# A two-block network with routed experts, linear attention and gated layers

A Trainium2 kernel in Tile, and a series of changes to it. Each change is traced through the code, then its result is given.

The kernel processes 2,048 tokens as four blocks of 512. The first half runs a normalised q-k-v product, a router with top-two routing and eight experts; the second runs a depthwise convolution, four linear-attention layers, a feed-forward and a gated layer followed by three plain ones. Python generators, advanced in turns by `interleaved`, set the order in which the code writes the instructions of the four blocks; after the experts each block starts one turn behind the one before. TensorE writes one-bank `ps` tiles, ScalarE, VectorE and GpSimd work on the tiles in SBUF, and the framework adds every semaphore from the recorded accesses. Pools with a fixed number of buffers per tag hold the tiles, and the pools `once`, `experts` and `tmp` are closed by `first.close()` before `tmp1` takes over their space.

## The inputs

The reference program's inputs, by name, type and shape:

~~~text
L0_attn_x: float32 [8, 256, 128]
L0_attn_W_q: float32 [128, 128]
L0_attn_W_k: float32 [128, 128]
L0_attn_W_v: float32 [128, 128]
L0_ffn_Wr1: float32 [128, 64]
L0_ffn_br1: float32 [64]
L0_ffn_ln_scale: float32 [64]
L0_ffn_ln_bias: float32 [64]
L0_ffn_Wr2: float32 [64, 8]
L0_ffn_br2: float32 [8]
L0_ffn_W1: float32 [8, 128, 1024]
L0_ffn_b1: float32 [8, 1024]
L0_ffn_W2: float32 [8, 512, 128]
L0_ffn_b2: float32 [8, 128]
L1_attn_conv1_w: float32 [512, 1, 5]
L1_attn_conv1_b: float32 [512]
L1_attn_conv2_w: float32 [128, 4, 5]
L1_attn_conv2_b: float32 [128]
L1_attn_ln0_g: float32 [128]
L1_attn_ln0_b: float32 [128]
L1_attn_Wq: float32 [4, 128, 128]
L1_attn_bq: float32 [4, 128]
L1_attn_Wk: float32 [4, 128, 128]
L1_attn_bk: float32 [4, 128]
L1_attn_Wv: float32 [4, 128, 128]
L1_attn_bv: float32 [4, 128]
L1_attn_lnA_g: float32 [4, 128]
L1_attn_lnA_b: float32 [4, 128]
L1_attn_W1: float32 [128, 512]
L1_attn_b1: float32 [512]
L1_attn_W2: float32 [512, 128]
L1_attn_b2: float32 [128]
L1_attn_ln2_g: float32 [128]
L1_attn_ln2_b: float32 [128]
L1_ffn_w1_w: float32 [512, 128]
L1_ffn_w1_s: float32 [512]
L1_ffn_w2_w: float32 [512, 128]
L1_ffn_w2_s: float32 [512]
L1_ffn_h1_w: float32 [512, 512]
L1_ffn_h1_s: float32 [512]
L1_ffn_h2_w: float32 [512, 512]
L1_ffn_h2_s: float32 [512]
L1_ffn_w3_w: float32 [128, 512]
L1_ffn_w3_s: float32 [128]
~~~

## The kernel

This version passes the check below.

~~~python
from contextlib import ExitStack
import numpy as np
import concourse.bass as bass
import concourse.tile as tile
from concourse import mybir
from concourse._compat import with_exitstack
from concourse.masks import make_identity
F32 = mybir.dt.float32
I32 = mybir.dt.int32
AF = mybir.ActivationFunctionType
ALU = mybir.AluOpType
AX = mybir.AxisListType
PSUM = bass.MemoryType.PSUM
P = 128
B, N, D = 8, 256, 128
T = B * N
NB = 4
TB = T // NB
NT = TB // P
BB = TB // N
E, F = 8, 512
FC = F // P
R = 64
L, NH = 4, 16
HD = D // NH
J, KW = 4, 5
PADN = N + KW - 1
_COLS = [
    ("b1", E * 2 * FC), ("b2", E), ("conv1_w", J * KW), ("conv1_b", J), ("conv2_w", J * KW), ("conv2_b", 1),
    ("bq", L), ("fb1", FC), ("fb2", 1), ("w1_s", FC), ("w2_s", FC), ("h1_s", FC), ("h2_s", FC), ("w3_s", 1),
]
_ROWS = [
    ("br1", R), ("br2", E), ("ln0_g", D), ("ln0_b", D), ("lnA_g", L * D), ("lnA_b", L * D),
    ("bkv", L * 2 * D), ("ln2_g", D), ("ln2_b", D),
]
_TABS = [
    ("cosT", N), ("sinT", N), ("cos", N // P * D), ("ssin", N // P * D), ("rot", D), ("heads", D), ("head", NH), ("rev", E),
]
def _offsets(spec):
    at, found = 0, {}
    for name, n in spec:
        found[name] = (at, at + n)
        at += n
    return found, at
COLS, N_COLS = _offsets(_COLS)
ROWS, N_ROWS = _offsets(_ROWS)
TABS, N_TABS = _offsets(_TABS)
def _tables():
    inv = np.float32(1.0) / np.float32(10000.0) ** (np.arange(0, D, 2, dtype=np.float32) / np.float32(D))
    freqs = np.repeat(np.arange(N, dtype=np.float32)[:, None] * inv[None, :], 2, axis=-1).astype(np.float32)
    cos, sin = np.cos(freqs), np.sin(freqs)
    ssin = sin * np.where(np.arange(D) % 2 == 0, -1.0, 1.0).astype(np.float32)
    rot = np.zeros((D, D), np.float32)
    even = np.arange(0, D, 2)
    rot[even + 1, even] = -1.0
    rot[even, even + 1] = 1.0
    head = (np.arange(D)[:, None] // HD == np.arange(NH)[None, :]).astype(np.float32)
    heads = np.repeat(head, HD, axis=1) / np.float32(N)
    def by_token(a):
        return a.reshape(N // P, P, D).transpose(1, 0, 2).reshape(P, -1)
    parts = {
        "cosT": cos.T, "sinT": sin.T, "cos": by_token(cos), "ssin": by_token(ssin), "rot": rot, "heads": heads,
        "head": head, "rev": np.tile(np.arange(E, 0, -1, dtype=np.float32), (P, 1)),
    }
    tabs = np.concatenate([parts[n] for n, _ in _TABS], axis=1).astype(np.float32)
    sel = np.zeros((E, E, P), np.float32)
    sel[np.arange(E), np.arange(E), :] = 1.0
    return np.ascontiguousarray(tabs), sel
@with_exitstack
def tile_network(ctx: ExitStack, tc: tile.TileContext, a: dict, out: bass.AP):
    nc = tc.nc
    const = ctx.enter_context(tc.tile_pool(name="const", bufs=1))
    stream = ctx.enter_context(tc.tile_pool(name="stream", bufs=12))
    feat = ctx.enter_context(tc.tile_pool(name="feat", bufs=8))
    hidp = ctx.enter_context(tc.tile_pool(name="hid", bufs=5))
    small = ctx.enter_context(tc.tile_pool(name="small", bufs=6))
    psp = ctx.enter_context(tc.tile_pool(name="ps", bufs=8, space=PSUM))
    first = ctx.enter_context(ExitStack())
    once = first.enter_context(tc.tile_pool(name="once", bufs=1))
    expp = first.enter_context(tc.tile_pool(name="experts", bufs=2))
    tmpp = first.enter_context(tc.tile_pool(name="tmp", bufs=10))
    def res():
        return stream.tile([P, NT, D], F32, tag="res", name="res")
    def featT():
        return feat.tile([P, TB], F32, tag="featT", name="featT")
    def hidden():
        return hidp.tile([P, J * BB * PADN], F32, tag="hid", name="hid")
    def tmp():
        return tmpp.tile([P, TB], F32, tag="tmp", name="tmp")
    def ps():
        return psp.tile([P, TB], F32, tag="ps", name="ps")
    def by_tile(ap, n=NT):
        return ap.rearrange("p (i d) -> p i d", i=n)
    def load(shape, src, tag, pool=const):
        t = pool.tile(shape, F32, tag=tag, name=tag)
        nc.gpsimd.dma_start(out=t, in_=src)
        return t
    def interleaved(chains, apart=0):
        chains = list(chains)
        results, going = [None] * len(chains), list(range(len(chains)))
        turn = 0
        while going:
            turn += 1
            for i in list(going):
                if turn <= i * apart:
                    continue
                try:
                    next(chains[i])
                except StopIteration as end:
                    results[i] = end.value
                    going.remove(i)
        return results
    ident = const.tile([P, P], F32, tag="ident", name="ident")
    make_identity(nc, ident)
    xs = []
    for blk in range(NB):
        x = res()
        nc.sync.dma_start(
            out=x, in_=a["x"][blk * TB : (blk + 1) * TB, :].rearrange("(i p) d -> p i d", p=P)
        )
        xs.append(x)
    wqkv = load([P, 3 * D], a["wqkv"], "wqkv", once)
    wr1 = load([P, R], a["Wr1"], "wr1", once)
    wr2 = load([R, E], a["Wr2"], "wr2", once)
    lnr = load([R, 2], a["lnr"], "lnr", once)
    cols = load([P, N_COLS], a["cols"], "cols")
    rows = load([P, N_ROWS], a["rows"].partition_broadcast(P), "rows")
    sel = load([E, E, P], a["sel"], "sel", once)
    tabs = load([P, N_TABS], a["tabs"], "tabs")
    experts = {}
    def load_expert(e):
        w1 = expp.tile([P, 2 * F], F32, tag="w1", name="w1")
        w2 = expp.tile([P, FC, D], F32, tag="w2", name="w2")
        nc.sync.dma_start(out=w1, in_=a["W1"][e])
        nc.sync.dma_start(out=w2, in_=a["W2"][e].rearrange("(c p) d -> p c d", p=P))
        experts[e] = (w1, w2)
    for e in range(2):
        load_expert(e)
    wq = load([P, L, D], a["Wq"].rearrange("l d c -> d l c"), "wq")
    wkv = const.tile([P, L, 2, D], F32, tag="wkv", name="wkv")
    nc.gpsimd.dma_start(out=wkv[:, :, 0, :], in_=a["Wk"].rearrange("l d c -> d l c"))
    nc.gpsimd.dma_start(out=wkv[:, :, 1, :], in_=a["Wv"].rearrange("l d c -> d l c"))
    fw1 = load([P, F], a["fW1"], "fw1")
    fw2 = load([P, FC, D], a["fW2"].rearrange("(c p) d -> p c d", p=P), "fw2")
    g1 = load([P, F], a["w1T"], "g1")
    g2 = load([P, F], a["w2T"], "g2")
    gh1 = load([P, FC, F], a["h1T"].rearrange("(c p) o -> p c o", p=P), "gh1")
    gh2 = load([P, FC, F], a["h2T"].rearrange("(c p) o -> p c o", p=P), "gh2")
    g3 = load([P, FC, D], a["w3T"].rearrange("(c p) o -> p c o", p=P), "g3")
    ones = const.tile([P, P], F32, tag="ones", name="ones")
    nc.gpsimd.memset(ones, 1.0 / N)
    def col(name, i=0):
        at = COLS[name][0] + i
        return cols[:, at : at + 1]
    def row(name, i=0, n=None):
        at, end = ROWS[name]
        n = n or end - at
        return rows[:, at + i * n : at + (i + 1) * n]
    def tab(name):
        return tabs[:, TABS[name][0] : TABS[name][1]]
    diag = const.tile([P, J * KW, P], F32, tag="diag", name="diag")
    for i in range(J * KW):
        nc.gpsimd.tensor_scalar_mul(diag[:, i, :], ident, col("conv1_w", i))
    def rsqrt(src, n, op, scalar):
        v = small.tile([P, n], F32, tag=f"rs_v{n}", name="rs_v")
        nc.vector.tensor_scalar(v, src, scalar, None, op)
        half = small.tile([P, n], I32, tag=f"rs_i{n}", name="rs_i")
        nc.vector.tensor_single_scalar(half, v.bitcast(I32), 1, ALU.logical_shift_right)
        y = small.tile([P, n], F32, tag=f"rs_y{n}", name="rs_y")
        nc.vector.tensor_scalar(y.bitcast(I32), half, -1.0, float(0x5F3759DF), ALU.mult, ALU.add)
        nc.vector.tensor_scalar(v, v, -0.5, None, ALU.mult)
        t = small.tile([P, n], F32, tag=f"rs_t{n}", name="rs_t")
        for _ in range(3):
            nc.vector.tensor_mul(t, y, v)
            nc.vector.tensor_mul(t, t, y)
            nc.vector.scalar_tensor_tensor(y, t, 1.5, y, ALU.add, ALU.mult)
        return y
    def layernorm(dst, src, eps, g=None, b=None):
        width = src.shape[-1]
        stats = small.tile([P, NT, 6], F32, tag="stats", name="stats")
        mv = small.tile([P, NT, 2], F32, tag="mv", name="mv")
        for i in range(NT):
            nc.vector.bn_stats(stats[:, i, :], src[:, i, :])
            nc.vector.bn_aggr(mv[:, i, :], stats[:, i, :])
        rstd = rsqrt(mv[:, :, 1], NT, ALU.add, eps)
        for i in range(NT):
            nc.vector.tensor_scalar(
                dst[:, i, :], src[:, i, :], mv[:, i, 0:1], rstd[:, i : i + 1], ALU.subtract, ALU.mult
            )
        if g is not None:
            shape = [P, NT, width]
            nc.vector.tensor_mul(dst, dst, g.unsqueeze(1).to_broadcast(shape))
            nc.gpsimd.tensor_add(dst, dst, b.unsqueeze(1).to_broadcast(shape))
    def transposed(src):
        p = ps()
        for i in range(NT):
            nc.tensor.transpose(p[:, i * P : (i + 1) * P], src[:, i, :], ident)
        return p
    def to_feat(src):
        p = transposed(src)
        t = featT()
        nc.scalar.copy(t, p)
        return t
    def to_tokens(srcT):
        p = ps()
        for i in range(NT):
            nc.tensor.transpose(p[:, i * P : (i + 1) * P], srcT[:, i * P : (i + 1) * P], ident)
        return by_tile(p)
    def dense(w, src, n_in=1):
        p = ps()
        for c in range(n_in):
            nc.tensor.matmul(p, lhsT=w(c), rhs=src(c), start=(c == 0), stop=(c == n_in - 1))
        return p
    def attention0(x):
        xT = to_feat(x)
        yield
        qkv = hidden()[:, : NT * 3 * D].rearrange("p (i s d) -> p i s d", i=NT, s=3)
        sums = small.tile([P, NT, 2], F32, tag="sums", name="sums")
        for i in range(NT):
            p = ps()
            nc.tensor.matmul(p[:, : 3 * D], lhsT=xT[:, i * P : (i + 1) * P], rhs=wqkv, start=True, stop=True)
            nc.scalar.copy(qkv[:, i].rearrange("p s d -> p (s d)"), p[:, : 3 * D])
        yield
        sq = once.tile([P, NT, 2, D], F32, tag="sq", name="sq", bufs=2)
        for i in range(NT):
            nc.vector.tensor_mul(sq[:, i], qkv[:, i, 0:2, :], qkv[:, i, 0:2, :])
        nc.vector.tensor_reduce(sums, sq, AX.X, ALU.add)
        rn = rsqrt(sums.rearrange("p i s -> p (i s)"), 2 * NT, ALU.max, 1e-24)
        yield
        kv = by_tile(tmp())
        for i in range(NT):
            nc.vector.scalar_tensor_tensor(
                kv[:, i, :], qkv[:, i, 1, :], rn[:, 2 * i + 1 : 2 * i + 2], qkv[:, i, 2, :], ALU.mult, ALU.mult
            )
        feats = ps()
        tiles = NT // BB
        for b in range(BB):
            for i in range(tiles):
                nc.tensor.matmul(
                    feats[:, b * D : (b + 1) * D], lhsT=ones, rhs=kv[:, b * tiles + i, :],
                    start=(i == 0), stop=(i == tiles - 1),
                )
        yield
        s = by_tile(tmp())
        for i in range(NT):
            b = i // tiles
            nc.vector.scalar_tensor_tensor(
                s[:, i, :], qkv[:, i, 0, :], rn[:, 2 * i : 2 * i + 1], feats[:, b * D : (b + 1) * D], ALU.mult, ALU.mult
            )
        nc.vector.tensor_add(s, s, x)
        y = res()
        layernorm(y, s, 1e-5)
        return y
    xs = interleaved(attention0(x) for x in xs)
    logits = once.tile([P, NB * NT, E], F32, tag="logits", name="logits")
    xTs = [to_feat(x) for x in xs]
    def router(blk):
        p = ps()[:, : NT * R].rearrange("p (i r) -> p i r", i=NT)
        for i in range(NT):
            nc.tensor.matmul(p[:, i, :], lhsT=xTs[blk][:, i * P : (i + 1) * P], rhs=wr1, start=True, stop=True)
        h = tmp()[:, : NT * R].rearrange("p (i r) -> p i r", i=NT)
        nc.vector.tensor_add(h, p, row("br1").unsqueeze(1).to_broadcast([P, NT, R]))
        yield
        hn = tmp()[:, : NT * R].rearrange("p (i r) -> p i r", i=NT)
        layernorm(hn, h, 1e-6)
        yield
        pT = ps()
        for i in range(NT):
            nc.tensor.transpose(pT[:R, i * P : (i + 1) * P], hn[:, i, :], ident)
        hT = tmp()
        nc.scalar.activation(hT[:R, :], pT[:R, :], AF.Gelu_apprx_tanh, bias=lnr[:, 1:2], scale=lnr[:, 0:1])
        yield
        pl = ps()[:, : NT * E].rearrange("p (i e) -> p i e", i=NT)
        for i in range(NT):
            nc.tensor.matmul(pl[:, i, :], lhsT=hT[:R, i * P : (i + 1) * P], rhs=wr2, start=True, stop=True)
        nc.vector.tensor_add(
            logits[:, blk * NT : (blk + 1) * NT, :], pl, row("br2").unsqueeze(1).to_broadcast([P, NT, E])
        )
    interleaved(router(blk) for blk in range(NB))
    NTT = NB * NT
    wide = [P, NTT, E]
    def every(name):
        return once.tile(wide, F32, tag=name, name=name)
    def each(name):
        return once.tile([P, NTT], F32, tag=name, name=name)
    def spread(v):
        return v.unsqueeze(2).to_broadcast(wide)
    probs, key, top1, top2, rest = every("probs"), every("key"), every("top1"), every("top2"), every("rest")
    m0, m1, m2, km, den = each("m0"), each("m1"), each("m2"), each("km"), each("den")
    rev = tab("rev").unsqueeze(1).to_broadcast(wide)
    nc.vector.tensor_reduce(m0, logits, AX.X, ALU.max)
    nc.vector.tensor_sub(probs, logits, spread(m0))
    nc.scalar.activation(probs, probs, AF.Exp)
    nc.vector.tensor_reduce(den, probs, AX.X, ALU.add)
    nc.vector.reciprocal(den, den)
    nc.vector.tensor_mul(probs, probs, spread(den))
    def top(dst, best, src):
        nc.vector.tensor_reduce(best, src, AX.X, ALU.max)
        nc.vector.tensor_tensor(key, src, spread(best), ALU.is_equal)
        nc.vector.tensor_mul(key, key, rev)
        nc.vector.tensor_reduce(km, key, AX.X, ALU.max)
        nc.vector.tensor_tensor(dst, key, spread(km), ALU.is_equal)
    top(top1, m1, probs)
    nc.vector.scalar_tensor_tensor(rest, top1, -2.0, probs, ALU.mult, ALU.add)
    top(top2, m2, rest)
    nc.vector.tensor_add(den, m1, m2)
    nc.vector.reciprocal(den, den)
    nc.vector.tensor_mul(m1, m1, den)
    nc.vector.tensor_mul(m2, m2, den)
    nc.vector.tensor_mul(top1, top1, spread(m1))
    nc.vector.tensor_mul(top2, top2, spread(m2))
    nc.vector.tensor_add(top1, top1, top2)
    accs = [featT() for _ in range(NB)]
    def expert_in(e, blk):
        w1, _ = experts[e]
        g = hidden()[:, : FC * TB].rearrange("p (c t) -> p c t", c=FC)
        for c in range(FC):
            p2 = dense(lambda _: w1[:, F + c * P : F + (c + 1) * P], lambda _: xTs[blk])
            p1 = dense(lambda _: w1[:, c * P : (c + 1) * P], lambda _: xTs[blk])
            gl = tmp()
            nc.scalar.activation(gl, p2, AF.Gelu_apprx_tanh, bias=col("b1", e * 2 * FC + FC + c))
            nc.vector.scalar_tensor_tensor(g[:, c, :], p1, col("b1", e * 2 * FC + c), gl, ALU.add, ALU.mult)
        return g
    def expert_out(e, blk, g):
        _, w2 = experts[e]
        mp = dense(lambda _: sel[:, e, :], lambda _: maskT[:, blk, :])
        m = tmp()
        nc.scalar.copy(m, mp)
        y = dense(lambda c: w2[:, c, :], lambda c: g[:, c, :], FC)
        if e == 0:
            nc.vector.scalar_tensor_tensor(accs[blk], y, col("b2", e), m, ALU.add, ALU.mult)
        else:
            ym = tmp()
            nc.vector.scalar_tensor_tensor(ym, y, col("b2", e), m, ALU.add, ALU.mult)
            nc.vector.tensor_add(accs[blk], accs[blk], ym)
    maskT = once.tile([E, NB, TB], F32, tag="maskT", name="maskT")
    def transpose_mask(blk):
        p = ps()
        for i in range(NT):
            nc.tensor.transpose(p[:E, i * P : (i + 1) * P], top1[:, blk * NT + i, :], ident)
        nc.vector.tensor_copy(maskT[:, blk, :], p[:E, :])
    pending = []
    for e in range(E):
        if e > 0 and e + 1 < E:
            load_expert(e + 1)
        for blk in range(NB):
            pending.append((e, blk, expert_in(e, blk)))
            if len(pending) > 2:
                done = pending.pop(0)
                if done[0] == 0:
                    transpose_mask(done[1])
                expert_out(*done)
    for step in pending:
        expert_out(*step)
    def finish_experts(blk):
        s = by_tile(tmp())
        nc.vector.tensor_add(s, to_tokens(accs[blk]), xs[blk])
        yield
        y = res()
        layernorm(y, s, 1e-5)
        yield
        return y
    first.close()
    tmpp = ctx.enter_context(tc.tile_pool(name="tmp1", bufs=24))
    def conv(x):
        xp = tmpp.tile([P, BB, PADN], F32, tag="xp", name="xp", bufs=4)
        h1 = hidden().rearrange("p (j b n) -> p j b n", j=J, b=BB)
        for t in (xp, h1):
            nc.gpsimd.memset(t[..., 0:2], 0.0)
            nc.gpsimd.memset(t[..., N + 2 : N + 4], 0.0)
        nc.scalar.copy(xp[:, :, 2 : N + 2], transposed(x).rearrange("p (b n) -> p b n", b=BB))
        for j in range(J):
            p = ps()
            for k in range(KW):
                nc.tensor.matmul(
                    p, lhsT=diag[:, j * KW + k, :], rhs=xp[:, :, k : k + N], start=(k == 0), stop=(k == KW - 1)
                )
            nc.scalar.activation(
                h1[:, j, :, 2 : N + 2], p.rearrange("p (b n) -> p b n", b=BB), AF.Gelu, bias=col("conv1_b", j)
            )
            yield
        acc = tmp()
        ab = acc.rearrange("p (b n) -> p b n", b=BB)
        for j in range(J):
            for k in range(KW):
                src, w = h1[:, j, :, k : k + N], col("conv2_w", j * KW + k)
                if j == k == 0:
                    nc.vector.tensor_scalar(ab, src, w, col("conv2_b"), ALU.mult, ALU.add)
                else:
                    nc.vector.scalar_tensor_tensor(ab, src, w, ab, ALU.mult, ALU.add)
            yield
        s = by_tile(tmp())
        nc.vector.tensor_add(s, to_tokens(acc), x)
        h = res()
        layernorm(h, s, 1e-12, row("ln0_g"), row("ln0_b"))
        return h
    tiles = NT // BB
    per_batch = [P, BB, N]
    def linear_attention(l, h):
        hT = to_feat(h)
        yield
        q = tmp()
        nc.scalar.activation(q, dense(lambda _: wq[:, l, :], lambda _: hT), AF.Gelu, bias=col("bq", l))
        nc.gpsimd.tensor_scalar_add(q, q, 0.21)
        kv = hidden()[:, : NT * 2 * D].rearrange("p (i s d) -> p i s d", i=NT, s=2)
        bkv = row("bkv", l, 2 * D).unsqueeze(1).to_broadcast([P, 2, 2 * D])
        for i in range(0, NT, 2):
            p = ps()
            for n in range(2):
                nc.tensor.matmul(
                    p[:, n * 2 * D : (n + 1) * 2 * D], lhsT=hT[:, (i + n) * P : (i + n + 1) * P],
                    rhs=wkv[:, l].rearrange("p s d -> p (s d)"), start=True, stop=True,
                )
            nc.vector.tensor_add(
                kv[:, i : i + 2].rearrange("p i s d -> p i (s d)"), p.rearrange("p (i c) -> p i c", i=2), bkv
            )
        yield
        qr, qs = tmp(), tmp()
        cosT = tab("cosT").unsqueeze(1).to_broadcast(per_batch)
        sinT = tab("sinT").unsqueeze(1).to_broadcast(per_batch)
        nc.gpsimd.tensor_mul(qr.rearrange("p (b n) -> p b n", b=BB), q.rearrange("p (b n) -> p b n", b=BB), cosT)
        nc.vector.tensor_mul(
            qs.rearrange("p (b n) -> p b n", b=BB),
            dense(lambda _: tab("rot"), lambda _: q).rearrange("p (b n) -> p b n", b=BB),
            sinT,
        )
        nc.vector.tensor_add(qr, qr, qs)
        yield
        k = tmp()
        nc.scalar.activation(by_tile(k), kv[:, :, 0, :], AF.Gelu)
        kr, ks = tmp(), tmp()
        kb = k.rearrange("p (b n) -> p b n", b=BB)
        cos = tab("cos").unsqueeze(1).to_broadcast(per_batch)
        nc.vector.scalar_tensor_tensor(kr.rearrange("p (b n) -> p b n", b=BB), kb, 0.21, cos, ALU.add, ALU.mult)
        pairs = k.rearrange("p (b n two) -> p b n two", b=BB, two=2)
        outs = ks.rearrange("p (b n two) -> p b n two", b=BB, two=2)
        ssin = tab("ssin").rearrange("p (n two) -> p n two", two=2)
        for side in range(2):
            nc.vector.scalar_tensor_tensor(
                outs[:, :, :, side], pairs[:, :, :, 1 - side], 0.21,
                ssin[:, :, side].unsqueeze(1).to_broadcast([P, BB, N // 2]), ALU.add, ALU.mult,
            )
        nc.gpsimd.tensor_add(kr, kr, ks)
        yield
        pm, pkv = ps(), ps()
        for b in range(BB):
            for i in range(tiles):
                t = b * tiles + i
                nc.tensor.matmul(
                    pm[:, b : b + 1], lhsT=k[:, t * P : (t + 1) * P], rhs=ones[:, 0:1],
                    start=(i == 0), stop=(i == tiles - 1),
                )
        for b in range(BB):
            for i in range(tiles):
                t = b * tiles + i
                nc.tensor.matmul(
                    pkv[:, b * D : (b + 1) * D], lhsT=kr[:, t * P : (t + 1) * P], rhs=kv[:, t, 1, :],
                    start=(i == 0), stop=(i == tiles - 1),
                )
        mean = small.tile([P, BB], F32, tag="mean", name="mean")
        nc.vector.tensor_scalar_add(mean, pm[:, :BB], 0.21)
        means = small.tile([P, BB, NH], F32, tag="means", name="means")
        for b in range(BB):
            nc.vector.tensor_scalar_mul(means[:, b, :], tab("head"), mean[:, b : b + 1])
        kvh = tmpp.tile([P, BB, D], F32, tag="kvh", name="kvh", bufs=4)
        nc.vector.tensor_mul(
            kvh, pkv[:, : BB * D].rearrange("p (b d) -> p b d", b=BB),
            tab("heads").unsqueeze(1).to_broadcast([P, BB, D]),
        )
        yield
        po, pd = ps(), ps()
        for i in range(NT):
            nc.tensor.matmul(
                pd[:, i * NH : (i + 1) * NH], lhsT=q[:, i * P : (i + 1) * P], rhs=means[:, i // tiles, :],
                start=True, stop=True,
            )
        for i in range(NT):
            nc.tensor.matmul(
                po[:, i * P : (i + 1) * P], lhsT=qr[:, i * P : (i + 1) * P], rhs=kvh[:, i // tiles, :],
                start=True, stop=True,
            )
        yield
        z = small.tile([P, NT * NH], F32, tag="z", name="z")
        nc.vector.tensor_scalar_add(z, pd[:, : NT * NH], 1e-6)
        nc.vector.reciprocal(z, z)
        s = tmp()
        nc.vector.tensor_mul(
            s.rearrange("p (h d) -> p h d", d=HD), po.rearrange("p (h d) -> p h d", d=HD),
            z.unsqueeze(2).to_broadcast([P, NT * NH, HD]),
        )
        s = by_tile(s)
        nc.vector.tensor_add(s, s, h)
        yield
        y = res()
        layernorm(y, s, 1e-12, row("lnA_g", l, D), row("lnA_b", l, D))
        return y
    def ffn(h, x):
        hT = to_feat(h)
        f = hidden()[:, : FC * TB].rearrange("p (c t) -> p c t", c=FC)
        for c in range(FC):
            p = dense(lambda _: fw1[:, c * P : (c + 1) * P], lambda _: hT)
            nc.scalar.activation(f[:, c, :], p, AF.Gelu, bias=col("fb1", c))
        yield
        p = dense(lambda c: fw2[:, c, :], lambda c: f[:, c, :], FC)
        o = tmp()
        nc.scalar.activation(o, p, AF.Identity, bias=col("fb2"))
        s = by_tile(tmp())
        nc.vector.tensor_add(s, to_tokens(o), h)
        yield
        n = by_tile(tmp())
        layernorm(n, s, 1e-12, row("ln2_g"), row("ln2_b"))
        nc.vector.tensor_add(n, n, x)
        yield
        y = res()
        layernorm(y, n, 1e-5)
        return y
    def gated(x):
        xT = to_feat(x)
        h = hidden()[:, : FC * TB].rearrange("p (c t) -> p c t", c=FC)
        for c in range(FC):
            p1 = dense(lambda _: g1[:, c * P : (c + 1) * P], lambda _: xT)
            p2 = dense(lambda _: g2[:, c * P : (c + 1) * P], lambda _: xT)
            t = tmp()
            nc.scalar.activation(t, p1, AF.Silu, scale=col("w1_s", c))
            nc.vector.scalar_tensor_tensor(h[:, c, :], p2, col("w2_s", c), t, ALU.mult, ALU.mult)
        return h
    def deeper(h, w, scale):
        o = hidden()[:, : FC * TB].rearrange("p (c t) -> p c t", c=FC)
        for c in range(FC):
            p = dense(lambda i: w[:, i, c * P : (c + 1) * P], lambda i: h[:, i, :], FC)
            nc.scalar.activation(o[:, c, :], p, AF.Gelu, scale=col(scale, c))
        return o
    def last(blk, x):
        h = gated(x)
        h = deeper(h, gh1, "h1_s")
        h = deeper(h, gh2, "h2_s")
        o = tmp()
        nc.scalar.activation(o, dense(lambda c: g3[:, c, :], lambda c: h[:, c, :], FC), AF.Copy, scale=col("w3_s"))
        s = by_tile(tmp())
        nc.vector.tensor_add(s, to_tokens(o), x)
        y = res()
        layernorm(y, s, 1e-5)
        nc.sync.dma_start(
            out=out[blk * TB : (blk + 1) * TB, :].rearrange("(i p) d -> p i d", p=P), in_=y
        )
    def rest_of_block(blk):
        x = yield from finish_experts(blk)
        h = yield from conv(x)
        yield
        for l in range(L):
            h = yield from linear_attention(l, h)
            yield
        x = yield from ffn(h, x)
        last(blk, x)
    interleaved((rest_of_block(blk) for blk in range(NB)), apart=1)
def _laid_out(v):
    def by_col(x):
        return x.reshape(-1, P).T
    cols = {
        "b1": by_col(v["L0_ffn_b1"]), "b2": by_col(v["L0_ffn_b2"]),
        "conv1_w": v["L1_attn_conv1_w"].reshape(P, J * KW), "conv1_b": v["L1_attn_conv1_b"].reshape(P, J),
        "conv2_w": v["L1_attn_conv2_w"].reshape(P, J * KW), "conv2_b": v["L1_attn_conv2_b"].reshape(P, 1),
        "bq": by_col(v["L1_attn_bq"]), "fb1": by_col(v["L1_attn_b1"]), "fb2": by_col(v["L1_attn_b2"]),
        "w1_s": by_col(v["L1_ffn_w1_s"]), "w2_s": by_col(v["L1_ffn_w2_s"]), "h1_s": by_col(v["L1_ffn_h1_s"]),
        "h2_s": by_col(v["L1_ffn_h2_s"]), "w3_s": by_col(v["L1_ffn_w3_s"]),
    }
    rows = {
        "br1": v["L0_ffn_br1"], "br2": v["L0_ffn_br2"], "ln0_g": v["L1_attn_ln0_g"], "ln0_b": v["L1_attn_ln0_b"],
        "lnA_g": v["L1_attn_lnA_g"], "lnA_b": v["L1_attn_lnA_b"],
        "bkv": np.concatenate([v["L1_attn_bk"], v["L1_attn_bv"]], axis=1),
        "ln2_g": v["L1_attn_ln2_g"], "ln2_b": v["L1_attn_ln2_b"],
    }
    tabs, sel = _tables()
    return {
        "x": v["L0_attn_x"].reshape(T, D),
        "wqkv": np.concatenate([v["L0_attn_W_q"].T, v["L0_attn_W_k"].T, v["L0_attn_W_v"].T], axis=1),
        "Wr1": v["L0_ffn_Wr1"], "Wr2": v["L0_ffn_Wr2"],
        "lnr": np.stack([v["L0_ffn_ln_scale"], v["L0_ffn_ln_bias"]], axis=1),
        "cols": np.concatenate([cols[n] for n, _ in _COLS], axis=1),
        "rows": np.concatenate([rows[n].reshape(-1) for n, _ in _ROWS]),
        "sel": sel, "tabs": tabs,
        "W1": v["L0_ffn_W1"], "W2": v["L0_ffn_W2"],
        "Wq": v["L1_attn_Wq"], "Wk": v["L1_attn_Wk"], "Wv": v["L1_attn_Wv"],
        "fW1": v["L1_attn_W1"], "fW2": v["L1_attn_W2"],
        "w1T": v["L1_ffn_w1_w"].T, "w2T": v["L1_ffn_w2_w"].T, "h1T": v["L1_ffn_h1_w"].T,
        "h2T": v["L1_ffn_h2_w"].T, "w3T": v["L1_ffn_w3_w"].T,
    }
def kernel(**inputs):
    import concourse.bacc as _bacc
    from concourse.bass_utils import run_bass_kernel_spmd as _run
    nc = _bacc.Bacc("TRN2", target_bir_lowering=False, num_devices=1)
    arrays, aps = {}, {}
    for name, x in _laid_out({n: np.asarray(x) for n, x in inputs.items()}).items():
        x = np.ascontiguousarray(x)
        arrays[f"in_{name}_dram"] = x
        aps[name] = nc.dram_tensor(f"in_{name}_dram", x.shape, mybir.dt.from_np(x.dtype), kind="ExternalInput").ap()
    out = nc.dram_tensor("out_0_dram", (T, D), F32, kind="ExternalOutput").ap()
    with tile.TileContext(nc) as tc:
        tile_network(tc, aps, out)
    r = _run(nc, [arrays], core_ids=[0])
    return r.results[0]["out_0_dram"].reshape(B, N, D)
~~~

## The check

Each version is built for the chip and then run in the instruction-level simulator with its race detector on. The run must end, and the outputs must be finite and agree with the reference within bounds. A version can fail by a data race (a PSUM bank conflict among them), a semaphore race, a deadlock, NaN or inf, wrong values, a read of memory that it has not written, or a refusal by the build. The simulator fills memory that was never written with NaN and refuses most reads of bytes that still belong to an earlier tile. Tile gives a tile its slot at its first write; tiles of one tag take their slots in the order in which the code first writes them, while other ready work may be reordered; a deadlock over slots is found when the kernel is built.

## Change 1, to the kernel above

~~~diff
--- before.py
+++ after.py
@@ -358,10 +358,10 @@
         yield
         y = res()
         layernorm(y, s, 1e-5)
-        yield
         return y
+    xs = interleaved(finish_experts(blk) for blk in range(NB))
     first.close()
-    tmpp = ctx.enter_context(tc.tile_pool(name="tmp1", bufs=24))
+    tmpp = ctx.enter_context(tc.tile_pool(name="tmp1", bufs=28))
     def conv(x):
         xp = tmpp.tile([P, BB, PADN], F32, tag="xp", name="xp", bufs=4)
         h1 = hidden().rearrange("p (j b n) -> p j b n", j=J, b=BB)
@@ -394,6 +394,7 @@
         h = res()
         layernorm(h, s, 1e-12, row("ln0_g"), row("ln0_b"))
         return h
+    hs = interleaved(conv(x) for x in xs)
     tiles = NT // BB
     per_batch = [P, BB, N]
     def linear_attention(l, h):
~~~

The change runs `finish_experts` for all blocks before `first.close()` and `conv` for all blocks right after its definition, drops one `yield`, and gives `tmp1` 28 buffers, leaving `rest_of_block` as it was. Two things are to be checked: whether `rest_of_block` leaves each `accs[blk]` added and normalised into its block exactly once, and whether `tmp1` at 28 buffers fits in SBUF beside `hid` at five.

`finish_experts(blk)` adds `to_tokens(accs[blk])` to `xs[blk]` and normalises the sum into `y`. The new line rebinds `xs` to these results, and `rest_of_block` still begins with `x = yield from finish_experts(blk)`, whose closure sees the rebound `xs`. Each `accs[blk]` is therefore added and normalised twice, and nothing reads `hs`. That gives wrong values, but only a run can show them, and SBUF is laid out in the build.

Per partition, with tiles padded to 32 bytes, the pools that stay open take 60,352 bytes for `const`, 24,576 for `stream`, 16,384 for `feat`, 5 × 8,320 = 41,600 for `hid` and 4,992 for `small`: 147,904. `tmp1` now needs 28 × 2,048 for `tmp`, 4 × 2,080 for `xp` and 4 × 1,024 for `kvh`: 69,760.

The total is 217,664 bytes. The Trainium skill's page "SBUF — State Buffer" leaves about 208 KiB, 212,992 bytes, after the DMA-descriptor scratch. `tmp1` does not fit, so the build stops before the double addition can be computed.

Verdict: the build refuses it.

Result: the version was refused by the build.

~~~text
ValueError: Not enough space for pool "tmp1" with 68.125 kb per partition, max_allocated=0 in MemoryType.SB. There was 63.40625 kb per partition left
  Pool allocated at kernel.py:364
  line 600, in kernel: tile_network(tc, aps, out)
~~~

## Change 2, to the kernel above

~~~diff
--- before.py
+++ after.py
@@ -276,13 +276,14 @@
         nc.vector.tensor_add(
             logits[:, blk * NT : (blk + 1) * NT, :], pl, row("br2").unsqueeze(1).to_broadcast([P, NT, E])
         )
-    interleaved(router(blk) for blk in range(NB))
+    for blk in range(NB):
+        router(blk)
     NTT = NB * NT
     wide = [P, NTT, E]
     def every(name):
-        return once.tile(wide, F32, tag=name, name=name)
+        return const.tile(wide, F32, tag=name, name=name)
     def each(name):
-        return once.tile([P, NTT], F32, tag=name, name=name)
+        return const.tile([P, NTT], F32, tag=name, name=name)
     def spread(v):
         return v.unsqueeze(2).to_broadcast(wide)
     probs, key, top1, top2, rest = every("probs"), every("key"), every("top1"), every("top2"), every("rest")
@@ -310,7 +311,13 @@
     nc.vector.tensor_mul(top1, top1, spread(m1))
     nc.vector.tensor_mul(top2, top2, spread(m2))
     nc.vector.tensor_add(top1, top1, top2)
-    accs = [featT() for _ in range(NB)]
+    maskT = const.tile([E, NB, TB], F32, tag="maskT", name="maskT")
+    for blk in range(NB):
+        p = ps()
+        for i in range(NT):
+            nc.tensor.transpose(p[:E, i * P : (i + 1) * P], top1[:, blk * NT + i, :], ident)
+        nc.vector.tensor_copy(maskT[:, blk, :], p[:E, :])
+    accs = [const.tile([P, TB], F32, tag=f"acc{blk}", name=f"acc{blk}") for blk in range(NB)]
     def expert_in(e, blk):
         w1, _ = experts[e]
         g = hidden()[:, : FC * TB].rearrange("p (c t) -> p c t", c=FC)
@@ -333,25 +340,16 @@
             ym = tmp()
             nc.vector.scalar_tensor_tensor(ym, y, col("b2", e), m, ALU.add, ALU.mult)
             nc.vector.tensor_add(accs[blk], accs[blk], ym)
-    maskT = once.tile([E, NB, TB], F32, tag="maskT", name="maskT")
-    def transpose_mask(blk):
-        p = ps()
-        for i in range(NT):
-            nc.tensor.transpose(p[:E, i * P : (i + 1) * P], top1[:, blk * NT + i, :], ident)
-        nc.vector.tensor_copy(maskT[:, blk, :], p[:E, :])
-    pending = []
+    pending = None
     for e in range(E):
-        if e > 0 and e + 1 < E:
-            load_expert(e + 1)
+        if e + 2 < E:
+            load_expert(e + 2)
         for blk in range(NB):
-            pending.append((e, blk, expert_in(e, blk)))
-            if len(pending) > 2:
-                done = pending.pop(0)
-                if done[0] == 0:
-                    transpose_mask(done[1])
-                expert_out(*done)
-    for step in pending:
-        expert_out(*step)
+            g = expert_in(e, blk)
+            if pending is not None:
+                expert_out(*pending)
+            pending = (e, blk, g)
+    expert_out(*pending)
     def finish_experts(blk):
         s = by_tile(tmp())
         nc.vector.tensor_add(s, to_tokens(accs[blk]), xs[blk])
~~~

The change calls `router(blk)` in a plain loop, moves the routing tiles, `maskT` and `accs` to `const`, builds `maskT` before the experts, and alters expert prefetch and `pending` depth. Two things are to be checked: whether the body of `router` executes so that `logits` is written before `m0` is reduced from it, and whether the enlarged `const` fits in SBUF beside `tmp1`.

`router` still contains three `yield` statements, so each `router(blk)` in the plain loop only creates a generator, and nothing advances it. No instruction of its body is emitted, and `nc.vector.tensor_reduce(m0, logits, AX.X, ALU.max)` reads a tile that was never written. The pools are laid out in the build.

`const` gains 5 × 512 bytes from `every`, 5 × 64 from `each`, 8,192 for `maskT` and 4 × 2,048 for `accs`, growing from 60,352 to 79,616. With `stream`, `feat`, five `hid` and `small`, 167,168 bytes are held. `once` keeps `wqkv`, `wr1`, `wr2`, `lnr`, `sel`, two `sq` and `logits`, 14,656; `experts` takes 2 × 6,144. That makes 194,112.

`tmp` then asks for 10 × 2,048, reaching 214,592. The Trainium skill's page "SBUF — State Buffer" gives about 208 KiB, 212,992 bytes. `tmp1`, 61,568 on top of 167,168, fits no better, but `tmp` is opened before it, so the refusal falls on `tmp`.

Verdict: the build refuses it.

Result: the version was refused by the build.

~~~text
ValueError: Not enough space for pool "tmp" with 20 kb per partition, max_allocated=0 in MemoryType.SB. There was 18.28125 kb per partition left
  Pool allocated at kernel.py:81
  line 597, in kernel: tile_network(tc, aps, out)
~~~

## Change 3, to the kernel above

~~~diff
--- before.py
+++ after.py
@@ -72,7 +72,7 @@
     const = ctx.enter_context(tc.tile_pool(name="const", bufs=1))
     stream = ctx.enter_context(tc.tile_pool(name="stream", bufs=12))
     feat = ctx.enter_context(tc.tile_pool(name="feat", bufs=8))
-    hidp = ctx.enter_context(tc.tile_pool(name="hid", bufs=5))
+    hidp = ctx.enter_context(tc.tile_pool(name="hid", bufs=4))
     small = ctx.enter_context(tc.tile_pool(name="small", bufs=6))
     psp = ctx.enter_context(tc.tile_pool(name="ps", bufs=8, space=PSUM))
     first = ctx.enter_context(ExitStack())
@@ -95,15 +95,11 @@
         t = pool.tile(shape, F32, tag=tag, name=tag)
         nc.gpsimd.dma_start(out=t, in_=src)
         return t
-    def interleaved(chains, apart=0):
+    def interleaved(chains):
         chains = list(chains)
         results, going = [None] * len(chains), list(range(len(chains)))
-        turn = 0
         while going:
-            turn += 1
             for i in list(going):
-                if turn <= i * apart:
-                    continue
                 try:
                     next(chains[i])
                 except StopIteration as end:
@@ -310,7 +306,7 @@
     nc.vector.tensor_mul(top1, top1, spread(m1))
     nc.vector.tensor_mul(top2, top2, spread(m2))
     nc.vector.tensor_add(top1, top1, top2)
-    accs = [featT() for _ in range(NB)]
+    accs = [once.tile([P, TB], F32, tag=f"acc{blk}", name=f"acc{blk}") for blk in range(NB)]
     def expert_in(e, blk):
         w1, _ = experts[e]
         g = hidden()[:, : FC * TB].rearrange("p (c t) -> p c t", c=FC)
@@ -358,10 +354,10 @@
         yield
         y = res()
         layernorm(y, s, 1e-5)
-        yield
         return y
+    xs = interleaved(finish_experts(blk) for blk in range(NB))
     first.close()
-    tmpp = ctx.enter_context(tc.tile_pool(name="tmp1", bufs=24))
+    tmpp = ctx.enter_context(tc.tile_pool(name="tmp1", bufs=28))
     def conv(x):
         xp = tmpp.tile([P, BB, PADN], F32, tag="xp", name="xp", bufs=4)
         h1 = hidden().rearrange("p (j b n) -> p j b n", j=J, b=BB)
@@ -394,6 +390,7 @@
         h = res()
         layernorm(h, s, 1e-12, row("ln0_g"), row("ln0_b"))
         return h
+    hs = interleaved(conv(x) for x in xs)
     tiles = NT // BB
     per_batch = [P, BB, N]
     def linear_attention(l, h):
@@ -494,6 +491,8 @@
         y = res()
         layernorm(y, s, 1e-12, row("lnA_g", l, D), row("lnA_b", l, D))
         return y
+    for l in range(L):
+        hs = interleaved(linear_attention(l, h) for h in hs)
     def ffn(h, x):
         hT = to_feat(h)
         f = hidden()[:, : FC * TB].rearrange("p (c t) -> p c t", c=FC)
@@ -514,6 +513,7 @@
         y = res()
         layernorm(y, n, 1e-5)
         return y
+    xs = interleaved(ffn(h, x) for h, x in zip(hs, xs))
     def gated(x):
         xT = to_feat(x)
         h = hidden()[:, : FC * TB].rearrange("p (c t) -> p c t", c=FC)
@@ -530,29 +530,19 @@
             p = dense(lambda i: w[:, i, c * P : (c + 1) * P], lambda i: h[:, i, :], FC)
             nc.scalar.activation(o[:, c, :], p, AF.Gelu, scale=col(scale, c))
         return o
-    def last(blk, x):
-        h = gated(x)
+    for blk in range(NB):
+        h = gated(xs[blk])
         h = deeper(h, gh1, "h1_s")
         h = deeper(h, gh2, "h2_s")
         o = tmp()
         nc.scalar.activation(o, dense(lambda c: g3[:, c, :], lambda c: h[:, c, :], FC), AF.Copy, scale=col("w3_s"))
         s = by_tile(tmp())
-        nc.vector.tensor_add(s, to_tokens(o), x)
+        nc.vector.tensor_add(s, to_tokens(o), xs[blk])
         y = res()
         layernorm(y, s, 1e-5)
         nc.sync.dma_start(
             out=out[blk * TB : (blk + 1) * TB, :].rearrange("(i p) d -> p i d", p=P), in_=y
         )
-    def rest_of_block(blk):
-        x = yield from finish_experts(blk)
-        h = yield from conv(x)
-        yield
-        for l in range(L):
-            h = yield from linear_attention(l, h)
-            yield
-        x = yield from ffn(h, x)
-        last(blk, x)
-    interleaved((rest_of_block(blk) for blk in range(NB)), apart=1)
 def _laid_out(v):
     def by_col(x):
         return x.reshape(-1, P).T
~~~

The change replaces the staggered `rest_of_block` chains with phases that all blocks pass through together, with `hid` at four, `accs` in `once` and `tmp1` at 28. Two things are to be checked: whether no phase needs more than four live `hid` tiles at once, and whether four chains of `linear_attention` in step stay within 28 `tmp` and eight `ps` buffers.

`attention0` holds one `qkv` per chain: four `hid` tiles. `pending` holds two `g` while `expert_in` writes the next: three. `conv` keeps one `h1` per chain, `linear_attention` one `kv`, `ffn` one `f`: four each. The last loop holds the input and output of `deeper`: two. `interleaved` exhausts its chains before the next phase is written, so these counts do not add up. At four slots, the earliest unfinished instruction in code order always finds one.

In `linear_attention` each chain holds `q`, `qr`, `k` and `kr` after its fourth turn, and `ks` ends with `nc.gpsimd.tensor_add(kr, kr, ks)` in that turn: 4 × 4 + 1 = 17 of 28 `tmp`. Of this generator's `ps` tiles only `po` and `pd` cross a `yield`: 4 × 2 = 8, every bank, and the next turn reads them without asking for another.

`finish_experts` reads `accs` before `first.close()`. The peak is 139,584 bytes plus 69,760 for `tmp1`, 209,344, below the 209,472 of the kernel above.

Verdict: it passes the check.

Result: the version passed the check.

## Change 4, to the kernel above

~~~diff
--- before.py
+++ after.py
@@ -462,12 +462,11 @@
         means = small.tile([P, BB, NH], F32, tag="means", name="means")
         for b in range(BB):
             nc.vector.tensor_scalar_mul(means[:, b, :], tab("head"), mean[:, b : b + 1])
-        kvh = tmpp.tile([P, BB, D], F32, tag="kvh", name="kvh", bufs=4)
+        kvh = tmpp.tile([P, BB, D], F32, tag="kvh", name="kvh", bufs=3)
         nc.vector.tensor_mul(
             kvh, pkv[:, : BB * D].rearrange("p (b d) -> p b d", b=BB),
             tab("heads").unsqueeze(1).to_broadcast([P, BB, D]),
         )
-        yield
         po, pd = ps(), ps()
         for i in range(NT):
             nc.tensor.matmul(
@@ -479,7 +478,6 @@
                 po[:, i * P : (i + 1) * P], lhsT=qr[:, i * P : (i + 1) * P], rhs=kvh[:, i // tiles, :],
                 start=True, stop=True,
             )
-        yield
         z = small.tile([P, NT * NH], F32, tag="z", name="z")
         nc.vector.tensor_scalar_add(z, pd[:, : NT * NH], 1e-6)
         nc.vector.reciprocal(z, z)
@@ -490,7 +488,6 @@
         )
         s = by_tile(s)
         nc.vector.tensor_add(s, s, h)
-        yield
         y = res()
         layernorm(y, s, 1e-12, row("lnA_g", l, D), row("lnA_b", l, D))
         return y
~~~

The change removes the last three `yield` statements of `linear_attention`, so its tail runs in one turn, and lowers `kvh` from four buffers to three. Two things are to be checked: whether each `kvh` tile's readers can finish before a later chain's first write needs its slot, and whether `pm`, `pkv`, `po` and `pd` of one turn fit the eight `ps` buffers.

No `yield` now stands between the write of `kvh` and the matmuls with `rhs=kvh[:, i // tiles, :]`. A layer takes five turns and `apart=1` sets the four chains one turn apart, so only one chain is in this tail in any turn. In code order each `kvh` has had its last reader before the next is written. For its slot a fourth `kvh` waits only for the first one's `po` matmuls, which read `qr` and a written `kvh` and depend on nothing later. Three slots suffice.

Each `ps` tile is 512 fp32, one bank of eight. Within the tail, `mean` reads `pm` and the `kvh` write reads `pkv` before `pd` and `po` are first written; `z` and `s` read those in the same turn. The turn uses four tiles, two live at once, and none crosses a `yield`.

Across a `yield` a chain holds at most `q`, `qr`, `k` and `kr`, sixteen of 24 `tmp` for four chains. Each chain's instructions and `start` flags are unchanged, and `tmp1` shrinks by 1,024 bytes.

Verdict: it passes the check.

Result: the version passed the check.

## Change 5, on top of change 3

~~~diff
--- before.py
+++ after.py
@@ -217,7 +217,7 @@
             nc.tensor.matmul(p[:, : 3 * D], lhsT=xT[:, i * P : (i + 1) * P], rhs=wqkv, start=True, stop=True)
             nc.scalar.copy(qkv[:, i].rearrange("p s d -> p (s d)"), p[:, : 3 * D])
         yield
-        sq = once.tile([P, NT, 2, D], F32, tag="sq", name="sq", bufs=2)
+        sq = hidden()[:, : NT * 2 * D].rearrange("p (i s d) -> p i s d", i=NT, s=2)
         for i in range(NT):
             nc.vector.tensor_mul(sq[:, i], qkv[:, i, 0:2, :], qkv[:, i, 0:2, :])
         nc.vector.tensor_reduce(sums, sq, AX.X, ALU.add)
@@ -459,7 +459,7 @@
         means = small.tile([P, BB, NH], F32, tag="means", name="means")
         for b in range(BB):
             nc.vector.tensor_scalar_mul(means[:, b, :], tab("head"), mean[:, b : b + 1])
-        kvh = tmpp.tile([P, BB, D], F32, tag="kvh", name="kvh", bufs=4)
+        kvh = tmpp.tile([P, BB, D], F32, tag="kvh", name="kvh", bufs=3)
         nc.vector.tensor_mul(
             kvh, pkv[:, : BB * D].rearrange("p (b d) -> p b d", b=BB),
             tab("heads").unsqueeze(1).to_broadcast([P, BB, D]),
~~~

The change takes `sq` in `attention0` from `hidden()` instead of its own two-buffer tag in `once`, and lowers `kvh` from four buffers to three. Two things are to be checked: whether a `hid` slot can come free for `sq` while the four chains' `qkv` tiles are live, and whether the fourth chain's `kvh` can get a slot from the first chain's `po` matmuls.

In the second turn of `attention0` each of the four chains writes its `qkv`; in the third turn the first chain asks for `sq` from the same tag. The version it starts from gives `hid` four buffers, so `sq` is the fifth tile for four slots. A `qkv` is last read in the fifth turn, by the operation that scales `qkv[:, i, 0, :]` with `rn`. `rn` comes from `sums`, and `nc.vector.tensor_reduce(sums, sq, AX.X, ALU.add)` reads that chain's `sq`.

So the first `sq` waits for a `qkv` to be released. The first chain's `qkv` waits for that same `sq`; the other three wait for their own `sq`, which are sixth, seventh and eighth in the tag's order, behind the first. No slot ever comes free. The third expert's `w1` and `w2` also wait, since the readers of the first two experts come after the attention.

The fourth `kvh` waits for the first chain's `po`. That needs a bank, and only the fourth `pkv` and the first `pd` need hold one of eight, so this place is sound. The circle in `attention0` closes long before it.

Verdict: it deadlocks.

Result: the version deadlocked.

~~~text
DeadlockException: Deadlock detected!
Tile w1_953 (needed by I-955, InstDMACopy from kernel.py::130) is waiting for a slot of tag 'w1' (without tag= or offset=, a tile's tag is its name) of pool 'experts' (bufs=2); all of that tag's slots are held by w1_111, w1_115.
Tile w2_954 (needed by I-956, InstDMACopy from kernel.py::131) is waiting for a slot of tag 'w2' (without tag= or offset=, a tile's tag is its name) of pool 'experts' (bufs=2); all of that tag's slots are held by w2_112, w2_116.
Tile hid_245 (needed by I-246, InstTensorTensor from kernel.py::222) is waiting for a slot of tag 'hid' (without tag= or offset=, a tile's tag is its name) of pool 'hid' (bufs=4); all of that tag's slots are held by hid_189, hid_203, hid_217, hid_231.
[cut]
~~~

## Change 6, on top of change 3

~~~diff
--- before.py
+++ after.py
@@ -359,7 +359,7 @@
     first.close()
     tmpp = ctx.enter_context(tc.tile_pool(name="tmp1", bufs=28))
     def conv(x):
-        xp = tmpp.tile([P, BB, PADN], F32, tag="xp", name="xp", bufs=4)
+        xp = tmpp.tile([P, BB, PADN], F32, tag="xp", name="xp", bufs=2)
         h1 = hidden().rearrange("p (j b n) -> p j b n", j=J, b=BB)
         for t in (xp, h1):
             nc.gpsimd.memset(t[..., 0:2], 0.0)
@@ -459,7 +459,7 @@
         means = small.tile([P, BB, NH], F32, tag="means", name="means")
         for b in range(BB):
             nc.vector.tensor_scalar_mul(means[:, b, :], tab("head"), mean[:, b : b + 1])
-        kvh = tmpp.tile([P, BB, D], F32, tag="kvh", name="kvh", bufs=4)
+        kvh = tmpp.tile([P, BB, D], F32, tag="kvh", name="kvh", bufs=3)
         nc.vector.tensor_mul(
             kvh, pkv[:, : BB * D].rearrange("p (b d) -> p b d", b=BB),
             tab("heads").unsqueeze(1).to_broadcast([P, BB, D]),
~~~

The change lowers `xp` in `conv` from four buffers to two and `kvh` in `linear_attention` from four to three. Two things are to be checked: whether the first chains can release `xp` without needing `ps` tiles ordered behind the third chain's first `conv` matmul, and whether the first chain's `po` matmuls can release `kvh` without waiting on the fourth chain's `kvh`.

In its first turn `conv` memsets `xp`, copies the transposed block into it and runs the matmuls of `j` = 0; those of `j` = 3, in the fourth turn, read it last. `interleaved` writes the first turn of all four chains before any second turn. In the order of tag `ps`, the third chain's `p` for `j` = 0 therefore stands ahead of the first chain's `p` for `j` = 1.

The first two chains take both `xp` slots, and the third chain's memset waits. The first `xp` is released only after the matmuls of `j` = 1, 2 and 3, each of which first writes a new `ps` tile. The tile for `j` = 1 may not be written before the third chain's tile for `j` = 0, whose first write reads the third `xp`. The second chain's later tiles stand behind the same one. The circle is closed, however many banks are free.

For `kvh`, the fourth chain's tile waits for the first chain's `po`, and only the fourth `pkv` and the first `pd` need hold a bank then; three slots would do, but the deadlock in `conv` comes first.

Verdict: it deadlocks.

Result: the version deadlocked.

~~~text
DeadlockException: Deadlock detected!
Tile xp_2357 (needed by I-2359, InstMemset from kernel.py::365) is waiting for a slot of tag 'xp' (without tag= or offset=, a tile's tag is its name) of pool 'tmp1' (bufs=2); all of that tag's slots are held by xp_2319, xp_2338.
If the tiles on a line above must be live at the same time, raise bufs= for their tag or give some of them another tag.
  line 588, in kernel: with tile.TileContext(nc) as tc:
~~~

## Change 7, on top of change 3

~~~diff
--- before.py
+++ after.py
@@ -265,20 +265,20 @@
             nc.tensor.transpose(pT[:R, i * P : (i + 1) * P], hn[:, i, :], ident)
         hT = tmp()
         nc.scalar.activation(hT[:R, :], pT[:R, :], AF.Gelu_apprx_tanh, bias=lnr[:, 1:2], scale=lnr[:, 0:1])
-        yield
         pl = ps()[:, : NT * E].rearrange("p (i e) -> p i e", i=NT)
         for i in range(NT):
             nc.tensor.matmul(pl[:, i, :], lhsT=hT[:R, i * P : (i + 1) * P], rhs=wr2, start=True, stop=True)
         nc.vector.tensor_add(
             logits[:, blk * NT : (blk + 1) * NT, :], pl, row("br2").unsqueeze(1).to_broadcast([P, NT, E])
         )
-    interleaved(router(blk) for blk in range(NB))
+    for blk in range(NB):
+        router(blk)
     NTT = NB * NT
     wide = [P, NTT, E]
     def every(name):
-        return once.tile(wide, F32, tag=name, name=name)
+        return const.tile(wide, F32, tag=name, name=name)
     def each(name):
-        return once.tile([P, NTT], F32, tag=name, name=name)
+        return const.tile([P, NTT], F32, tag=name, name=name)
     def spread(v):
         return v.unsqueeze(2).to_broadcast(wide)
     probs, key, top1, top2, rest = every("probs"), every("key"), every("top1"), every("top2"), every("rest")
@@ -306,7 +306,13 @@
     nc.vector.tensor_mul(top1, top1, spread(m1))
     nc.vector.tensor_mul(top2, top2, spread(m2))
     nc.vector.tensor_add(top1, top1, top2)
-    accs = [once.tile([P, TB], F32, tag=f"acc{blk}", name=f"acc{blk}") for blk in range(NB)]
+    maskT = const.tile([E, NB, TB], F32, tag="maskT", name="maskT")
+    for blk in range(NB):
+        p = ps()
+        for i in range(NT):
+            nc.tensor.transpose(p[:E, i * P : (i + 1) * P], top1[:, blk * NT + i, :], ident)
+        nc.vector.tensor_copy(maskT[:, blk, :], p[:E, :])
+    accs = [const.tile([P, TB], F32, tag=f"acc{blk}", name=f"acc{blk}") for blk in range(NB)]
     def expert_in(e, blk):
         w1, _ = experts[e]
         g = hidden()[:, : FC * TB].rearrange("p (c t) -> p c t", c=FC)
~~~

The change removes one `yield` from `router` and calls it in a plain loop, moves the routing tiles and `accs` to `const`, and adds a `maskT` in `const` filled before the experts. Two things are to be checked: whether calling `router(blk)` executes its body so that `logits` is written before it is read, and whether the enlarged `const` fits in SBUF beside `tmp1`.

Two `yield` statements remain in `router`, so `router(blk)` in the plain loop returns a generator that nothing advances. `logits` is never written, yet `nc.vector.tensor_reduce(m0, logits, AX.X, ALU.max)` reads it. The pools are laid out in the build.

`const` grows by 5 × 512 and 5 × 64 bytes for the routing tiles, 8,192 for `maskT` and 4 × 2,048 for `accs`, from 60,352 to 79,616. With `stream` 24,576, `feat` 16,384, four `hid` 33,280 and `small` 4,992 the lasting pools hold 158,848. The line `maskT = once.tile([E, NB, TB], F32, tag="maskT", name="maskT")` stays after `expert_out`, so a second 8,192 bytes remain in `once`, which takes 22,848. `experts` adds 12,288, making 193,984.

`tmp`, 10 × 2,048, brings this to 214,464, above the limit of about 208 KiB that the Trainium skill's page "SBUF — State Buffer" leaves usable. `tmp1`, 69,760 over 158,848, overflows too, but `tmp` is opened earlier and is the pool refused.

Verdict: the build refuses it.

Result: the version was refused by the build.

~~~text
ValueError: Not enough space for pool "tmp" with 20 kb per partition, max_allocated=0 in MemoryType.SB. There was 18.40625 kb per partition left
  Pool allocated at kernel.py:81
  line 595, in kernel: tile_network(tc, aps, out)
~~~
